# A change to a kernel

A Trainium2 kernel in Tile. Each change is traced through the code before it is run; then its result is given, and at the end why.

## The inputs

From the reference program:

~~~python
kernel_name = 'mk_rec_standalone_d1_rec_5d73a8'
def setup_inputs(seed: int = 0):
    np.random.seed(seed)
    _w = jnp.asarray
    def _rec_inputs():
        import jax
        import jax.numpy as jnp
        _rk = jax.random.key(seed)
        r_feat = -0.000292821 + 1.00034 * jax.random.normal(jax.random.fold_in(_rk, 1), (16384, 256), jnp.float32)
        r_bids = jax.random.randint(jax.random.fold_in(_rk, 2), (16384,), 0, 8, jnp.int32)
        return r_feat, r_bids
    r_feat, r_bids = _rec_inputs()
    def _L0_rec_setup():
        import jax, jax.numpy as jnp
        import numpy as np
        B = 8
        LMAX = 3072
        IN_DIM = 256
        RED = 8
        EPS = 1e-05
        NEG = -1000000000.0
        key = jax.random.key(seed)
        ks = jax.random.split(key, 8)
        N = 16384
        d = IN_DIM
        dqk = d // RED
        feat = jax.random.normal(ks[0], (N, d), jnp.float32)
        bids = jnp.sort(jax.random.randint(ks[1], (N,), 0, B)).astype(jnp.int32)
        s = 1.0 / np.sqrt(d)
        Wq = jax.random.normal(ks[2], (d, dqk), jnp.float32) * s
        Wk = jax.random.normal(ks[3], (d, dqk), jnp.float32) * s
        Wv = jax.random.normal(ks[4], (d, d), jnp.float32) * s
        Wt = jax.random.normal(ks[5], (d, d), jnp.float32) * s
        gamma = jnp.ones((d,), jnp.float32)
        beta = jnp.zeros((d,), jnp.float32)
        return {'feat': feat, 'bids': bids, 'Wq': Wq, 'Wk': Wk, 'Wv': Wv, 'Wt': Wt, 'gamma': gamma, 'beta': beta}
    _L0_rec_all = _L0_rec_setup()
    _L0_rec_in = {k: v for k, v in _L0_rec_all.items() if k in ('Wq', 'Wk', 'Wv', 'Wt', 'gamma', 'beta', )}
    del _L0_rec_all
    return {
        "r_feat": r_feat,
        "r_bids": r_bids,
        "L0_rec_Wq": _L0_rec_in["Wq"],
        "L0_rec_Wk": _L0_rec_in["Wk"],
        "L0_rec_Wv": _L0_rec_in["Wv"],
        "L0_rec_Wt": _L0_rec_in["Wt"],
        "L0_rec_gamma": _L0_rec_in["gamma"],
        "L0_rec_beta": _L0_rec_in["beta"],
    }
~~~

## The kernel

This version passes the check below. Parts that the changes do not touch are left out, as marked.

~~~python
from contextlib import ExitStack
import concourse.bass as bass
import concourse.tile as tile
from concourse import mybir
from concourse.bass import ds, ts
from concourse.masks import make_identity
from concourse._compat import with_exitstack
F32 = mybir.dt.float32
I32 = mybir.dt.int32
BF16 = mybir.dt.bfloat16
F16 = mybir.dt.float16
AF = mybir.ActivationFunctionType
# ... lines 13 to 16 left out
P = 128
NB = 8
LMAX = 3072
EPS = 1e-5
NEG = -1.0e9
CH = 512
CT = CH // P
CAP = (LMAX // CH + 1) * CH
FT = 6
FW = FT * P
LT = 3
# ... lines 28 to 42 left out
):
    nc = tc.nc
    N, D = feat.shape
    DQ = wq.shape[1]
    J = N // P
    DH = D // P
    assert J == P and N == P * J and DH == 2 and DQ == 32
    const = ctx.enter_context(tc.tile_pool(name="const", bufs=1))
# ... lines 51 to 55 left out
    ident = const.tile([P, P], F32, name="ident")
    make_identity(nc, ident)
    ones = const.tile([P, P], F32, name="ones")
# ... lines 59 to 63 left out
    eps_t = const.tile([P, 1], F32, name="eps_t")
    nc.vector.memset(eps_t, EPS)
    ridx = const.tile([P, J], I32, name="ridx")
    with ExitStack() as att:
        keep = att.enter_context(tc.tile_pool(name="keep", bufs=1))
        n_bc = keep.tile([P, NB], F32, name="n_bc")
# ... lines 70 to 73 left out
        wvt = keep.tile([P, DH, D], F32, name="wvt")
        with ExitStack() as prep:
            pp = prep.enter_context(tc.tile_pool(name="prep", bufs=1))
# ... lines 77 to 80 left out
            PS = LMAX // J
            bs_i = pp.tile([P, J], I32, name="bs_i")
            nc.vector.memset(bs_i, -1)
            nc.sync.dma_start(bs_i[0 : P - PS, :], bids2[PS:P, :])
            wv_sb = pp.tile([P, DH, D], F32, name="wv_sb")
            nc.scalar.dma_start(wv_sb, wv.rearrange("(h p) m -> p h m", p=P))
            wt_sb = pp.tile([P, DH, D], F32, name="wt_sb")
# ... lines 88 to 103 left out
            irow = pp.tile([P, P], F32, name="irow")
            iota_f(irow, [[1, P]], 0, 0, [P, P], "irow_i")
            pcol = pp.tile([P, 1], F32, name="pcol")
            iota_f(pcol, [[0, 1]], 0, 1, [P, 1], "pcol_i")
            ecol = pp.tile([P, NB], F32, name="ecol")
            iota_f(ecol, [[1, NB]], 0, 0, [P, NB], "ecol_i")
            iota_f(iota_r, [[1, CAP]], 0, 0, [P, CAP], "iota_r_i")
            tri = pp.tile([P, P], F32, name="tri")
# ... lines 112 to 114 left out
            wvT = pp.tile([P, DH, D], F32, name="wvT")
# ... lines 116 to 127 left out
            b_f = pp.tile([P, J], F32, name="b_f")
            nc.vector.tensor_copy(b_f, b_i)
            bs_f = pp.tile([P, J], F32, name="bs_f")
            nc.vector.tensor_copy(bs_f, bs_i)
            first = pp.tile([P, NB], F32, name="first")
# ... lines 133 to 135 left out
            less = pp.tile([NB, P], F32, name="less")
            hit = pp.tile([NB, P], F32, name="hit")
            mid = pp.tile([NB, 1], F32, name="mid")
            go = pp.tile([NB, 1], F32, name="go")
# ... lines 140 to 173 left out
            st_bc = pp.tile([P, NB], F32, name="st_bc")
# ... lines 175 to 194 left out
            below, above, neg, same = tmp("below"), tmp("above"), tmp("neg"), tmp("same")
# ... lines 196 to 214 left out
            cbeg = pp.tile([P, NB], F32, name="cbeg")
# ... lines 216 to 221 left out
            base, n1 = pp.tile([P, NB], F32, name="base"), pp.tile([P, NB], F32, name="n1")
# ... lines 223 to 275 left out
            part = tmp("part")
# ... lines 277 to 283 left out
        seg = att.enter_context(tc.tile_pool(name="seg", bufs=1))
        work = att.enter_context(tc.tile_pool(name="work", bufs=2))
# ... lines 286 to 290 left out
        acc = seg.tile([P, CT, D], F32, name="acc")
        den = seg.tile([P, CT], F32, name="den")
        nmax = seg.tile([P, CT], F32, name="nmax")
        for b in range(NB):
# ... lines 295 to 314 left out
            with tc.tile_pool(name=f"psA{b}", bufs=2, space=PSUM) as psA:
# ... lines 316 to 348 left out
            with tc.tile_pool(name=f"psB{b}", bufs=2, space=PSUM) as psB:
# ... lines 350 to 404 left out
    tt = [fin.tile([P, GT, D], F32, name=f"tt{g}") for g in range(J // GT)]
# ... lines 406 to 454 left out
class Op:
    __slots__ = (
        "n", "eng", "emit", "dma", "when", "seq", "waits", "needed", "bit", "val",
        "know", "slot", "loose", "carrier", "quiet",
    )
class Program:
# ... lines 461 to 471 left out
        self.when = None
# ... lines 473 to 476 left out
    def box(self, ap):
        name = ap.tensor.name
        pat = [tuple(x) for x in ap.ap]
        if name not in self.where:
            lo = ap.offset
            hi = lo + sum((n - 1) * s for s, n in pat) + 1
            return name, 0, 1, lo, hi
        space, base, elem = self.where[name]
# ... lines 485 to 503 left out
        o.eng, o.emit, o.dma, o.when = eng, emit, dma, self.when
        o.needed, o.bit, o.val, o.slot, o.carrier = False, None, 0, None, None
# ... lines 506 to 563 left out
        base = self.known[eng]
# ... lines 565 to 596 left out
    def register(self, eng, e, ap, hi, lo=0):
# ... lines 598 to 626 left out
        done, at = set(), {e: 0 for e in ENGINES}
# ... lines 628 to 638 left out
    def run(self):
# ... lines 640 to 648 left out
        def emit(e, o):
            for d in o.waits:
                if d.dma:
                    e.wait_ge(rings[d.eng][d.slot], d.val)
# ... lines 653 to 657 left out
            elif o.dma:
                i.then_inc(rings[o.eng][o.slot], 16)
            elif o.needed and o.when is None:
                i.then_inc(sems[o.eng], 1)
        def stream(eng):
            ops = order[eng]
            def go(e):
                k = 0
                while k < len(ops):
                    o = ops[k]
                    if o.when is None:
                        emit(e, o)
                        k += 1
                        continue
                    end = k
                    while end < len(ops) and ops[end].when == o.when:
                        end += 1
                    with e.If(self.regs[(eng, o.when[0])] > o.when[1]):
                        for x in ops[k:end]:
                            emit(e, x)
                    k = end
# ... lines 679 to 688 left out
        self.pg, self.when = pg, when
    def __enter__(self):
        self.old, self.pg.when = self.pg.when, self.when
    def __exit__(self, *_):
        self.pg.when = self.old
class Fast(Program):
    def given(self, e, k):
        return _Given(self, (e, k))
    def mm(self, out, lhsT, rhs, start=True, stop=True):
        return self.op(
            "PE", lambda e: e.matmul(out, lhsT, rhs, start=start, stop=stop, skip_group_check=True),
            [lhsT, rhs], [out],
        )
    def tr(self, out, in_, ident):
        return self.op("PE", lambda e: e.transpose(out, in_, ident), [in_, ident], [out])
# ... lines 704 to 708 left out
    def copy(self, eng, out, in_):
        if eng == "ACT":
            return self.op("ACT", lambda e: e.copy(out, in_), [in_], [out])
        return self.op(eng, lambda e: e.tensor_copy(out, in_), [in_], [out])
    def tt(self, out, a, b, op, eng="DVE"):
        return self.op(eng, lambda e: e.tensor_tensor(out, a, b, op), [a, b], [out])
    def ts(self, out, a, s1, op0, s2=None, op1=ALU.bypass, accum=None, eng="DVE"):
        more = [x for x in (s1, s2) if x is not None and not isinstance(x, (int, float))]
        outs = [out] if accum is None else [out, accum]
        return self.op(
            eng,
            lambda e: e.tensor_scalar(out, a, s1, s2, op0, op1, accum_out=accum)
            if accum is not None
            else e.tensor_scalar(out, a, s1, s2, op0, op1),
            [a, *more], outs,
        )
    def stt(self, out, a, s, b, op0, op1, accum=None):
        more = [s] if not isinstance(s, (int, float)) else []
        outs = [out] if accum is None else [out, accum]
        return self.op(
            "DVE",
            lambda e: e.scalar_tensor_tensor(out, a, s, b, op0, op1, accum_out=accum)
            if accum is not None
            else e.scalar_tensor_tensor(out, a, s, b, op0, op1),
            [a, b, *more], outs,
        )
    def red(self, out, in_, op=ALU.add):
        return self.op("DVE", lambda e: e.tensor_reduce(out, in_, AX.X, op), [in_], [out])
    def scan(self, out, a, b):
        return self.op(
            "DVE", lambda e: e.tensor_tensor_scan(out, a, b, 0.0, ALU.mult, ALU.add), [a, b], [out]
        )
    def recip(self, out, in_):
        return self.op("DVE", lambda e: e.reciprocal(out, in_), [in_], [out])
    def tr32(self, out, in_):
        return self.op("DVE", lambda e: e.transpose(out, in_), [in_], [out])
    def set(self, eng, out, value):
        return self.op(eng, lambda e: e.memset(out, value), [], [out])
    def iota(self, out, pattern, mult):
        return self.op(
            "POOL",
            lambda e: e.iota(
                out, pattern=pattern, base=0, channel_multiplier=mult, allow_small_or_imprecise_dtypes=True
            ),
            [], [out],
        )
    def dma(self, queue, out, in_, after=()):
        return self.op(queue, lambda e: e.dma_start(out, in_), [in_], [out], dma=True, after=after)
# ... lines 757 to 774 left out
def fast_path(nc, feat, bids, wq, wk, wv, wt, gamma, beta, out, bad):
    N, D = feat.shape
    DQ = wq.shape[1]
    J = N // P
    DH = D // P
    assert J == P and N == P * J and DH == 2 and DQ == 32
    GT = 8
    NG = J // GT
    NL = NB + 1
    TT = NB * FT
    QA, QB = 4 * P, 2 * P
    pg = Fast(nc)
# ... lines 787 to 806 left out
    xs = new("xs", [P, TT, D])
    tk = new("tk", [P, TT, D])
    hot = new("hot", [P, NG // 2, GT, P], BF16)
    pa, vs, q, k = [None] * 2, [None] * 2, [None] * 2, [None] * 2
    lm = new("lm", [P, NL, J + 3], BF16)
    ge = new("ge", [P, 2, FT * P], BF16)
    it16 = new("it16", [P, FT * P], F16)
# ... lines 814 to 816 left out
    vs[0] = new("vs0", [P, FT, D + 1])
# ... lines 818 to 820 left out
    vs[1] = new("vs1", [P, FT, D + 1])
    pb = new("pb", [P, FT, QB])
    w4, wvt = new("w4", [P, DH, P]), new("wvt", [P, DH, D])
# ... lines 824 to 828 left out
    ident, ones, irow = new("ident", [P, P]), new("ones", [P, P]), new("irow", [P, P])
    ones_n = new("ones_n", [P, P])
    acc = new("acc", [P, 2, D])
    by_reads = new("by_reads", [P, 3, P])
    ecat = new("ecat", [P, 2, D])
    xl, tl = new("xl", [P, LT, D]), new("tl", [P, LT, D])
# ... lines 835 to 841 left out
    pcol, pm, emod = new("pcol", [P, 1]), new("pm", [P, 1]), new("emod", [P, 1])
    ecol, rcol = new("ecol", [P, NB]), new("rcol", [P, FT])
    cbeg, cend, n_bc = new("cbeg", [P, NL]), new("cend", [P, NL]), new("n_bc", [P, NL])
    n_1 = new("n_1", [P, NL])
    later = new("later", [P, 2])
    mask, idx, idg = new("mask", [P, TT]), new("idx", [P, TT + LT], I32), new("idg", [P, TT + LT], I32)
    reads_r, rdens = new("reads_r", [P, TT]), new("rdens", [P, TT])
    jc, lr, pad = new("jc", [P, FT]), new("lr", [P, FT]), new("pad", [P, FT])
    xsum, negx, cqk, rc = new("xsum", [P, 2]), new("negx", [P, 2]), new("cqk", [P, 1]), new("rc", [P, 1])
    eidx, ridl, idxo = new("eidx", [P, 1], I32), new("ridl", [P, LT], I32), new("idxo", [P, LT], I32)
    eps_t, spot, spot2 = new("eps_t", [P, 1]), new("spot", [P, 1]), new("spot2", [P, 1])
    armf, arm = new("armf", [1, NB]), new("arm", [1, 2 * NB], I32)
    upto = new("upto", [1, NB], I32)
    tiles_i, writes = new("tiles_i", [1, NB], I32), new("writes", [1, 1], I32)
    gb = new("gb", [P, 2, 32])
# ... lines 857 to 864 left out
    both = new("both", [P, 2, 2, NB])
    we = new("we", [2 * NB, P])
    cnt_f, turn_of = new("cnt_f", [P, NL]), new("turn_of", [1, NG])
# ... lines 868 to 878 left out
    wv_sb, wt_sb, wvT = tmp("wv_sb", [P, DH, D]), tmp("wt_sb", [P, DH, D]), tmp("wvT", [P, DH, D])
    zt = tmp("zt", [P, D])
    b_i, bs_i = (tmp(x, [P, J], I32) for x in ("b_i", "bs_i"))
    tri, onesb, sm, sa, sc_ = (
        tmp("tri", [P, P], BF16), tmp("onesb", [P, P], BF16), tmp("sm", [P, P]), tmp("sa", [P, P]),
        tmp("sc", [P, P]),
    )
    bs_f, own0, own1, neg = (tmp(x, [P, J]) for x in ("bs_f", "own0", "own1", "neg"))
    nwi, wfl = tmp("nwi", [P, 2], I32), tmp("wfl", [P, 2])
    less, hit1, hit2, popc, stv, lowp = (
        tmp(x, [P, NB]) for x in ("less", "hit1", "hit2", "popc", "stv", "lowp")
    )
    graw = tmp("graw", [P, 2, 32])
    o3 = tmp("o3", [P, NB, J])
    m3, w3 = tmp("m3", [P, NB, J]), tmp("w3", [P, NB, J])
    br_i = tmp("br_i", [P, J], I32)
    b_f, br_f, tok, same, own = (tmp(x, [P, J]) for x in ("b_f", "br_f", "tok", "same", "own"))
    lose, reads, row = (tmp(x, [P, J]) for x in ("lose", "reads", "row"))
    pci = tmp("pci", [P, 1], I32)
    st_bc, st_lo, st_hi = (tmp(x, [P, NB]) for x in ("st_bc", "st_lo", "st_hi"))
# ... lines 899 to 903 left out
    grp, parts_i = tmp("grp", [1, NB]), tmp("parts_i", [P, 1], I32)
    room.enter_context(nc.sbuf_tensor("arena", [P, (end - start + 127) // 4], F32))
    bank = []
    for i in range(8):
        h = room.enter_context(nc.psum_tensor(f"ps{i}", [P, 512], F32))
        pg.place(h, f"PS{i}", 0, 4)
        bank.append(h)
    ps_s, ps_o, ps_m = bank[0:4], bank[4:6], bank[6:8]
    turn = [0]
    def nb():
        turn[0] += 1
        return ps_m[turn[0] % 2]
    ORDER = (0, 1, 2, 3, 4, 5, 6, 15, 14, 13, 12, 7, 8, 9, 10, 11)
    t_rows = nc.dram_tensor("t_rows", [NB * FW, D], F32, kind="Internal").ap()
    row_of = nc.dram_tensor("row_of", [N, 1], I32, kind="Internal").ap()
    reads_of = nc.dram_tensor("reads_of", [N, 1], F32, kind="Internal").ap()
    edge_of = nc.dram_tensor("edge_of", [N], BF16, kind="Internal").ap()
    def over_j(x, n=NB):
        return x.unsqueeze(2).to_broadcast([P, n, J])
    def over_e(x, n=NB):
        return x.unsqueeze(1).to_broadcast([P, n, J])
    def by_token(dst, x3):
        pg.red(dst, x3.rearrange("p e j -> p j e"))
# ... lines 927 to 968 stand in the diff
        pg.dma("SP", graw[s, 1, :], beta.rearrange("(c i) -> c i", i=32))
    def cast_bids():
        pg.copy("DVE", b_f[:], b_i[:])
    def prefix(lo, hi, ps=None):
        n = hi - lo
        ps = ps or nb()
# ... lines 975 to 994 stand in the diff
            pg.ts(mask[:, at_ : at_ + T], rcol[:, 0:T], n_1[:, e : e + 1], ALU.is_ge, NEG, ALU.mult)
            if e < NB - 2:
                pg.ts(reads_r[:, at_ : at_ + T], rcol[:, 0:T], n_bc[:, e : e + 1], ALU.is_lt)
    def list_half(e, h, ps):
        at_ = e * FT
        s3 = slice(3 * h, 3 * h + 3)
        pc = ps[:, 0 : 3 * (J + 3)].rearrange("p (t x) -> p t x", t=3)
        for t in range(3):
            for s in range(2):
                pg.mm(
                    pc[:, t, :], ge[:, s, (3 * h + t) * P : (3 * h + t + 1) * P], lm[:, e, :],
                    start=(s == 0), stop=(s == 1),
                )
        def col(c):
            return pc[:, :, J + c : J + c + 1].rearrange("p t x -> p (t x)")
        def finish():
            pg.tt(lr[:, s3], rcol[:, s3], col(0), ALU.subtract)
            pg.tt(lr[:, s3], lr[:, s3], col(1), ALU.subtract)
            for t in range(3):
                c = 3 * h + t
                pg.ts(
                    junk[t % 2][:], pc[:, t, 0:J], lr[:, c : c + 1], ALU.is_le, None, ALU.add,
                    accum=jc[:, c : c + 1],
                )
            pg.tt(jc[:, s3], jc[:, s3], pad[:, s3], ALU.add)
            pg.stt(idx[:, at_ + 3 * h : at_ + 3 * h + 3], col(2), float(J), jc[:, s3], ALU.mult, ALU.add)
            for t in range(3 * h, 3 * h + 3):
# ... lines 1022 to 1031 stand in the diff
            pg.gather(reads_r[:, m : m + 1], reads_of, idx[:, m : m + 1], N)
    def present(e, t):
        return ExitStack() if t < 4 else pg.given(e, t - 4)
    def into_xT(h, lo, hi, src):
        pg.act(xT[:, h, lo:hi], src, AF.Identity, bias=negx[:, h : h + 1])
    def xt_main(e, h):
        b = nb()
        for t in range(4):
            pg.tr(b[:, t * P : (t + 1) * P], xs[:, e * FT + t, h * P : (h + 1) * P], ident[:])
        into_xT(h, 0, QA, b[:])
    def xt_rest(e):
        b = nb()
        for t in range(4, 6):
            with present(e, t):
                for h in range(DH):
                    lo = h * QB + (t - 4) * P
                    pg.tr(b[:, lo : lo + P], xs[:, e * FT + t, h * P : (h + 1) * P], ident[:])
        with present(e, 4):
            for h in range(DH):
                into_xT(h, QA, QA + QB, b[:, h * QB : (h + 1) * QB])
    def project(e, c):
        b = nb()
        lo, n = c * QA, (QA if c == 0 else QB)
        for t in (None,) if c == 0 else (4, 5):
            at0, w = (0, QA) if t is None else ((t - 4) * P, P)
            with present(e, t or 0):
                for h in range(DH):
                    pg.mm(
                        b[:, at0 : at0 + w], w4[:, h, :], xT[:, h, lo + at0 : lo + at0 + w],
                        start=(h == 0), stop=(h == DH - 1),
                    )
        qe, ke = q[e % 2], k[e % 2]
        with present(e, 4 * c):
            pg.act(qe[0:96, lo : lo + n], b[0:96, 0:n], AF.Identity, bias=cqk[0:96, :])
            pg.act(qe[96:P, lo : lo + n], b[0:32, 0:n], AF.Identity, bias=cqk[0:32, :])
            for t in range(n // P):
                g = 32 * t
                pg.copy("DVE", ke[g : g + 32, c, :], b[96:P, t * P : (t + 1) * P])
    def values(e, c, only=None):
        b = nb()
        for i in range(2):
            t = 2 * c + i
            with present(e, t):
                for h in range(DH):
                    pg.mm(
                        b[:, i * D : (i + 1) * D], xT[:, h, t * P : (t + 1) * P], wvt[:, h, :],
                        start=(h == 0), stop=(h == DH - 1),
                    )
        with present(e, 2 * c):
            pg.copy("ACT", vs[e % 2][:, 2 * c : 2 * c + 2, 0:D], b[:].rearrange("p (t d) -> p t d", t=2))
    def scores(e, c, tiles):
        qe, ke = q[e % 2], k[e % 2]
        def bank_of(t, lo, w):
            at0 = lo + (QB if t >= 4 and c == 1 else 0)
            return ps_s[t % 4][:, at0 : at0 + w]
        def product(t, lo, w):
            g = slice(32 * (t % 4), 32 * (t % 4) + 32)
            pg.mm(bank_of(t, lo, w), ke[g, t // 4, :], qe[g, c * QA + lo : c * QA + lo + w])
        if c == 0:
            for t in tiles:
                with present(e, t):
                    product(t, 0, QA)
            for t in tiles:
                with present(e, t):
                    m = e * FT + t
                    pg.act(pa[e % 2][:, t, :], bank_of(t, 0, QA), AF.Exp, bias=mask[:, m : m + 1])
# ... lines 1098 to 1101 left out
        with pg.given(e, 1):
            for t in range(5):
                product(t, P, P)
            product(5, 0, QB)
        for k_, parts in ((0, [(t, 0, P) for t in range(5)]), (1, [(t, P, P) for t in range(5)] + [(5, 0, QB)])):
# ... lines 1107 to 1110 left out
    def attend(e, u):
        po = ps_o[u % 2]
        src, w = (pa[e % 2], u) if u < 4 else (pb, u - 4)
        for t in (0, 1, 2, 4, 5, 3):
            with present(e, max(t, u)):
                pg.mm(
                    po[:, 0 : D + 1], src[:, t, w * P : (w + 1) * P], vs[e % 2][:, t, :],
                    start=(t == 0), stop=(t == 3),
                )
    def attended(e, u):
        po = ps_o[u % 2]
        m = e * FT + u
        last = e == NB - 1
        with present(e, u if last else 0):
            pg.recip(rdens[:, m : m + 1], po[:, D : D + 1])
        if last and u >= 4:
            pg.set("DVE", spot2[:], 0.0)
        with present(e, u if last else 0):
            pg.act(tk[:, m, :], po[:, 0:D], AF.Identity, scale=rdens[:, m : m + 1])
            if last:
                pg.act(sq[m % 4][:], po[:, 0:D], AF.Square, scale=rdens[:, m : m + 1])
        if last and u >= 4:
            pg.copy("ACT", spot[:], ones[:, 0:1])
        if u in (3, 5):
            lo, n = (0, 4) if u == 3 else (4, 2)
            r = e * FW + lo * P
            pg.dma(
                "SP", t_rows[r : r + n * P, :].rearrange("(t p) d -> p t d", p=P),
                tk[:, e * FT + lo : e * FT + lo + n, :],
            )
    def mark(po):
        pg.mm(po[:, 510:511], ident[:], ones[:, 0:1])
    def square(e, u):
        m = e * FT + u
        pg.act(sq[m % 4][:], tk[:, m, :], AF.Square)
    def moments(e, u):
        m = e * FT + u
        one = reads_r[:, m : m + 1]
        pg.stt(acc[:, 0, :], tk[:, m, :], one, acc[:, 0, :], ALU.mult, ALU.add)
        pg.stt(acc[:, 1, :], sq[m % 4][:], one, acc[:, 1, :], ALU.mult, ALU.add)
# ... lines 1151 to 1193 stand in the diff
        pg.stt(own1[:], tok[:], st_hi[:, e : e + 1], own1[:], ALU.is_lt, ALU.mult)
        pg.stt(lose[:], tok[:], st_bc[:, e : e + 1], same[:], ALU.is_lt, ALU.mult)
# ... lines 1196 to 1239 stand in the diff
    values(0, 1)
    scores(0, 0, range(4, 6))
    values(0, 2)
# ... lines 1243 to 1249 stand in the diff
            if work:
                work.pop(0)()
    def everyone():
        def a():
            pg.tt(m3[:], over_e(b_f[:]), over_j(ecol[:]), ALU.is_equal)
        def b():
            pg.tt(w3[:], m3[:], over_j(st_bc[:]), ALU.mult)
        def c():
            by_token(pos[:], w3[:])
            pg.tt(pos[:], tok[:], pos[:], ALU.subtract)
        def d():
            pg.ts(below[:], pos[:], -float(LMAX), ALU.is_lt)
            pg.ts(above[:], pos[:], float(LMAX), ALU.is_ge)
            pg.ts(neg[:], pos[:], 0.0, ALU.is_lt)
            pg.tt(lose[:], neg[:], below[:], ALU.subtract)
            pg.tt(lose[:], lose[:], same[:], ALU.mult)
            pg.tt(own[:], below[:], above[:], ALU.add)
            pg.tt(own[:], own[:], lose[:], ALU.add)
# ... lines 1268 to 1279 stand in the diff
            def by_g(x):
                return x.unsqueeze(1).to_broadcast([1, NB, NG])
            pg.ts(g16[:], irow[0:1, 0:NG], float(GT * P), ALU.mult)
            pg.tt(gcmp[:], by_e(st_hi[0:1, :]), by_g(g16[:]), ALU.is_gt)
            pg.ts(g16[:], g16[:], float(GT * P), ALU.add)
            pg.tt(gcmp2[:], by_g(g16[:]), by_e(st_lo[0:1, :]), ALU.is_gt)
            pg.tt(gcmp[:], gcmp[:], gcmp2[:], ALU.mult)
            pg.tt(gcmp[:], gcmp[:], by_g(turn_of[:]), ALU.mult)
            pg.red(grp[:], gcmp[:], ALU.max)
            pg.ts(upto[:], grp[:], 1.0, ALU.max)
            pg.copy("DVE", armf[:], tiles_i[:])
            pg.red(grp[:, 0:1], armf[:])
            pg.ts(writes[:], grp[:, 0:1], float(4 * NB + LT), ALU.add, 16.0, ALU.mult)
            pg.ts(over[:, 0:NB], n_bc[:, 0:NB], float(FW), ALU.is_ge)
            pg.ts(over[:, NB:NL], n_bc[:, NB:NL], float(LW), ALU.is_ge)
        def h():
            pg.copy("DVE", br_f[:], br_i[:])
            pg.tt(reads[:], br_f[:], b_f[:], ALU.is_equal)
            pg.stt(reads[:], pos[:], 0.0, reads[:], ALU.is_ge, ALU.mult)
            pg.tt(reads[:], reads[:], own[:], ALU.add)
            pg.dma("SP", reads_of.rearrange("(p j) x -> p (j x)", j=J), reads[:])
        return [a, b, c, d, f, g, h, g2]
    def tables():
        def a():
            pg.ts(frow[:], ecol[:], float(FW), ALU.mult)
            pg.stt(gbase[:], frow[:], 1.0, cbeg[:, 0:NB], ALU.subtract, ALU.add)
            pg.tt(w3[:], lm[:, 0:NB, 0:J], over_j(gbase[:]), ALU.add)
# ... lines 1307 to 1309 left out
        def c():
            by_token(row[:], w3[:])
            pg.copy("DVE", row_i[:], row[:])
            pg.dma("SP", row_of.rearrange("(p j) x -> p (j x)", j=J), row_i[:])
            pg.ts(row1[:], row[:], 1.0, ALU.add)
            pg.tt(row1[:], row1[:], own[:], ALU.mult)
        def side_row(side, a_, c_):
            def go():
                pg.ts(at1[:], pos[:], float(a_), ALU.is_equal)
                pg.stt(at2[:], pos[:], float(c_), at1[:], ALU.is_equal, ALU.add)
                pg.tt(at2[:], at2[:], row1[:], ALU.mult)
                pg.tt(w3[:], m3[:], over_e(at2[:]), ALU.mult)
                pg.red(both[:, 0, side, :], w3[:])
            return go
        def side_count(side, off):
            def go():
                pg.tt(w3[:], m3[:], over_e(off), ALU.mult)
                pg.red(both[:, 1, side, :], w3[:])
            return go
        def g():
            ps = ps_s[3]
            pg.mm(ps[:, 0 : 2 * NB], ones[:], both[:, 0, :, :].rearrange("p s e -> p (s e)"))
            pg.mm(ps[0 : 2 * NB, 256 : 256 + P], both[:, 1, :, :].rearrange("p s e -> p (s e)"), ones[:])
            e_ps = ps[:, 0 : 2 * NB].rearrange("p (s e) -> p s e", s=2)
            pg.ts(edge[:], e_ps, 0.0, ALU.is_equal)
            pg.stt(zrow[:], frow[:], 1.0, n_bc[:, 0:NB], ALU.add, ALU.add)
# ... lines 1336 to 1338 left out
            pg.ts(we[:], ps[0 : 2 * NB, 256 : 256 + P], 1.0 / N, ALU.mult)
            pg.ts(parts_i[:], pci[:], 2 * NB - 1, ALU.bitwise_and)
            pg.copy("DVE", emod[:], parts_i[:])
            pg.ts(parts_i[:], pci[:], 6 * NB, ALU.bitwise_and)
            pg.ts(later[:, 0:1], parts_i[:], float(2 * NB), ALU.is_ge, -1.0, ALU.mult)
            pg.ts(later[:, 1:2], parts_i[:], float(4 * NB), ALU.is_ge, -1.0, ALU.mult)
            pg.stt(
                pick[:], irow[:, 0 : 2 * NB], emod[:], edge[:].rearrange("p s e -> p (s e)"),
                ALU.is_equal, ALU.mult, accum=ecf[:],
            )
            pg.ts(zrow[:, 0:1], ecf[:], float((NB - 1) * FW), ALU.is_gt, float(N), ALU.mult)
            pg.stt(eidx[:], ecf[:], 1.0, zrow[:, 0:1], ALU.subtract, ALU.add)
        def h():
            pg.ts(at1[:], b_f[:], 99.0, ALU.subtract)
            pg.tt(at2[:], at1[:], below[:], ALU.mult)
            pg.stt(at1[:], at1[:], float(NB), above[:], ALU.add, ALU.mult)
            pg.stt(at_h[:], at2[:], 99.0, at1[:], ALU.add, ALU.add)
            pg.dma("SP", edge_of.rearrange("(p j) -> p j", j=J), at_h[:])
        def i():
            ed = edge[:].rearrange("p s e -> p (s e)").unsqueeze(1).to_broadcast([P, NB, 2 * NB])
            for u in range(FT):
                pg.ts(
                    sel[:, u, :].rearrange("p (r c) -> p r c", r=NB), ed, float((NB - 1) * FW + 1), ALU.subtract,
                    rcol[:, u : u + 1], ALU.is_equal,
# ... lines 1363 to 1365 left out
    def others():
        pg.ts(idxo[:], idx[:, TT : TT + LT], float(LMAX), ALU.add)
        for t in range(LT):
            pg.gather(ridl[:, t : t + 1], row_of, idxo[:, t : t + 1], N)
        for t in range(LT):
            pg.gather(xl[:, t, :], feat, idx[:, TT + t : TT + t + 1], N, track=False)
        for t in range(LT):
            pg.gather(tl[:, t, :], t_rows[0 : (NB - 2) * FW, :], ridl[:, t : t + 1], (NB - 2) * FW)
    def one_hot():
        C = NG // 2
        def part(c):
            def go():
                x = eb[c % 2]
                pg.set("DVE", x[:], 99.0)
                for r in range(2):
                    pg.dma(
                        "SP", x[64 * r : 64 * r + 6 * NB, :],
                        edge_of[ORDER[2 * c + r] * GT * P : (ORDER[2 * c + r] + 1) * GT * P].unsqueeze(0).to_broadcast(
                            [6 * NB, GT * P]
                        ),
                    )
            def end():
                pg.ts(hot[:, c, :, :], eb[c % 2][:].rearrange("e (p i) -> e i p", i=GT), emod[:], ALU.is_equal)
            return go, end
        ps = [part(c) for c in range(C)]
        todo = [ps[0][0]]
        for c in range(C):
            if c + 1 < C:
# ... lines 1394 to 1406 stand in the diff
        pg.dma("SP", fb[i % NF][:], feat3[ORDER[i]], after)
    def repeated(t):
        pg.act(ecat[:, 1, :], tl[:, t, :], AF.Square)
# ... lines 1410 to 1426 stand in the diff
        if e == 2:
            work.extend(one_hot())
            work.append(choose)
        ahead = e + 2
        LTs = FT if ahead < NB else LT
        for u in range(FT):
            if ahead <= NB and u == 0:
                first = list_half(ahead, 0, ps_s[2])
            attend(e, u)
            if ahead <= NB and u == 0:
# ... lines 1437 to 1443 stand in the diff
                values(n, 0)
            if u == 5:
                values(n, 1)
            attended(e, u)
            if u == 0:
                if ahead <= NB and LTs == FT:
                    second()
                if ahead == NB:
                    others()
                xt_main(n, 0)
                xt_main(n, 1)
            if u == 1:
                xt_rest(n)
                project(n, 0)
                scores(e, 1, None)
            if u == 3:
                project(n, 1)
                scores(n, 0, range(4))
            if u == 4:
                scores(n, 0, range(4, 6))
            if u == 5:
                values(n, 2)
            for x in ready:
                moments(*x)
# ... lines 1468 to 1473 left out
            if e == 0 and u in (1, 5):
                pg.copy("ACT", spot[:], ones[:, 0:1])
# ... lines 1476 to 1484 left out
            if e == 4 and u == 3:
                pg.set("POOL", tk[:, TT - 2 : TT, :], 0.0)
                pg.register("POOL", "writes", writes[:], 16 * (6 * NB + LT), 16 * (4 * NB + LT))
                for e_ in range(NB):
                    pg.register("POOL", ("g", e_), upto[0:1, e_ : e_ + 1], NG, 1)
                    pg.register("POOL", e_, tiles_i[0:1, e_ : e_ + 1], 2)
    slot(99)
# ... lines 1492 to 1496 left out
    edges = pg.gather(ecat[:, 0, :], t_rows[0 : (NB - 1) * FW, :], eidx[:], (NB - 1) * FW)
    def choose_rows(u):
        with present(e, u):
            pg.mm(b_e[:, 0:D], sel[:, u, :], tk[:, e * FT + u, :], start=False, stop=(u == 3))
    for u in range(4):
        attend(e, u)
        if u == 3:
            pg.mm(b_e[:, 0:D], ident[:], ecat[:, 0, :], start=True, stop=False)
# ... lines 1505 to 1582 left out
    def finish(w):
        pg.op("SP", lambda e: e.sem_inc(done, 1), [], [], after=[w])
# ... lines 1585 to 1627 left out
    for e in range(NB):
        pg.op("POOL", lambda x, e=e: (x.wait_ge(done, 1), x.wait_ge(done, pg.regs[("POOL", ("g", e))])), [], [])
# ... lines 1630 to 1637 left out
    pg.op("POOL", lambda x: x.wait_ge(done, NG), [], [], quiet=True)
# ... lines 1639 to 1645 left out
    first, last = min(s.num for s in held), max(s.num for s in held)
    assert (pg.loose.num, pg.done.num) == (first, first + 1)
    nc.gpsimd.sem_clear(range(first + 2, last + 1))
    nc.gpsimd.wait_ge(pg.loose, pg.regs[("POOL", "writes")])
    nc.gpsimd.sem_inc(pg.done, 1)
    nc.gpsimd.dma_reset(range(first, last + 1))
    nc.gpsimd.sem_clear(range(first, first + 2))
# ... lines 1653 to 1696 left out
~~~

## The check

Each version is built for the chip and then run in the instruction-level simulator with its race detector on. The run must end, and the outputs must be finite and agree with the reference within bounds. A version can fail by a data race, a semaphore race, a deadlock, NaN or inf, wrong values, a read of memory that it has not written, or a refusal by the build. The simulator fills memory that was never written with NaN and refuses most reads of bytes that still belong to an earlier tile. Tile gives a tile its slot at its first write; tiles of one tag take their slots in the order in which the code first writes them, while other ready work may be reordered; a deadlock over slots is found when the kernel is built.

## Change 1, to the kernel above

~~~diff
--- before.py
+++ after.py
@@ -927,42 +927,57 @@
     bids2 = bids.rearrange("(p j) -> p j", j=J)
     PS = LMAX // J
     pg.dma("SP", b_i[:], bids2)
-    for h in range(1):
-        pg.dma("ACT", wv_sb[:], wv.rearrange("(h p) m -> p h m", p=P))
-        pg.dma("ACT", wt_sb[:], wt.rearrange("(h p) m -> p h m", p=P))
-    for g in range(3):
-        pg.dma("ACT", w4[:, :, g * DQ : (g + 1) * DQ], wq.rearrange("(h p) m -> p h m", p=P))
-    pg.dma("ACT", w4[:, :, 3 * DQ : 4 * DQ], wk.rearrange("(h p) m -> p h m", p=P))
+    pg.dma("SP", w4[:, :, 0:DQ], wq.rearrange("(h p) m -> p h m", p=P))
+    pg.dma("SP", w4[:, :, 3 * DQ : 4 * DQ], wk.rearrange("(h p) m -> p h m", p=P))
+    pg.dma("ACT", wv_sb[:], wv.rearrange("(h p) m -> p h m", p=P))
+    pg.dma("ACT", wt_sb[:], wt.rearrange("(h p) m -> p h m", p=P))
     pg.iota(irow[:], [[1, P]], 0)
     pg.iota(pcol[:], [[0, 1]], 1)
+    pg.iota(pci[:], [[0, 1]], 1)
+    pg.iota(ecol[:], [[1, NB]], 0)
+    pg.set("POOL", zt[:], 0.0)
+    pg.iota(rcol[:], [[P, FT]], 1)
     pg.iota(it16[:], [[1, FT * P]], 0)
-    pg.iota(rcol[:], [[P, FT]], 1)
-    pg.iota(ecol[:], [[1, NB]], 0)
     pg.iota(tok[:], [[1, J]], J)
-    pg.iota(pci[:], [[0, 1]], 1)
-    pg.set("DVE", zt[:], 0.0)
+    pg.set("DVE", ones[:], 1.0)
     pg.set("DVE", onesb[:], 1.0)
-    pg.set("DVE", ones[:], 1.0)
-    pg.ts(pm[:], pcol[:], float(PS), ALU.is_lt)
-    pg.ts(tri[:], irow[:], pcol[:], ALU.is_gt)
-    pg.ts(ident[:], irow[:], pcol[:], ALU.is_equal)
     pg.set("DVE", bs_i[96:P, :], -1)
     pg.set("DVE", br_i[0:32, :], -1)
+    pg.ts(tri[:], irow[:], pcol[:], ALU.is_gt)
+    pg.ts(pm[:], pcol[:], float(PS), ALU.is_lt)
     pg.copy("DVE", lm[:, :, J + 2 : J + 3], pcol[:].unsqueeze(1).to_broadcast([P, NL, 1]))
-    pg.set("DVE", reads_r[:], 0.0)
-    pg.set("DVE", eps_t[:], EPS)
-    pg.set("DVE", ones_n[:], 1.0 / N)
-    pg.set("DVE", rdens[:], 1.0)
+    pg.ts(nwi[:, 0:1], pci[:], -1, ALU.mult)
+    pg.tt(nwi[:, 0:1], nwi[:, 0:1], pci[:], ALU.bitwise_and)
+    pg.copy("DVE", wfl[:, 0:1], nwi[:, 0:1])
+    pg.tt(wfl[:, 1:2], pcol[:], wfl[:, 0:1], ALU.subtract)
+    pg.tt(wfl[:, 0:1], pcol[:], wfl[:, 0:1], ALU.add)
+    pg.ts(sa[:], irow[:], pcol[:], ALU.is_ge)
+    pg.stt(sm[:], irow[:], wfl[:, 0:1], sa[:], ALU.is_lt, ALU.mult)
+    pg.ts(sc_[:], irow[:], wfl[:, 1:2], ALU.is_ge)
+    pg.tt(sm[:], sm[:], sc_[:], ALU.subtract)
+    pg.tt(sm[:], sm[:], sa[:], ALU.add)
     for eng in ENGINES:
         pg.leave(eng)
-    def zero_fill(e):
-        pg.dma("SP", xs[:, e * FT : (e + 1) * FT, :], zt[:].unsqueeze(1).to_broadcast([P, FT, D]))
-    zero_fill(0)
+    def blank(h):
+        for b in bank[h]:
+            pg.copy(
+                "ACT", b[:].rearrange("p (n c) -> p n c", n=4), ones[:].unsqueeze(1).to_broadcast([P, 4, P])
+            )
+    def zero_rows(e):
+        pg.copy("ACT", xs[:, e * FT : (e + 1) * FT, :], zt[:].unsqueeze(1).to_broadcast([P, FT, D]))
+    blank(slice(4, 6))
+    zero_rows(0)
+    blank(slice(0, 4))
+    for g in (1, 2):
+        pg.copy("ACT", w4[:, :, g * DQ : (g + 1) * DQ], w4[:, :, 0:DQ])
+    zero_rows(1)
     pg.dma("SP", bs_i[0 : P - PS, :], bids2[PS:P, :])
     pg.dma("SP", br_i[PS:P, :], bids2[0 : P - PS, :])
-    for e in range(1, NB):
-        zero_fill(e)
-    pg.set("DVE", graw[:], 0.0)
+    pg.set("POOL", reads_r[:], 0.0)
+    pg.set("POOL", eps_t[:], EPS)
+    pg.set("POOL", ones_n[:], 1.0 / N)
+    pg.set("POOL", rdens[:], 1.0)
+    pg.set("POOL", graw[:], 0.0)
     for i in range(4):
         s = slice(32 * i, 32 * i + NB)
         pg.dma("SP", graw[s, 0, :], gamma.rearrange("(c i) -> c i", i=32))
@@ -975,20 +990,27 @@
         last = lm[:, lo:hi, J - 1 : J].rearrange("p e x -> p (e x)")
         pg.mm(ps[:, 0:n], tri[:], last)
         pg.mm(ps[:, n : 2 * n], onesb[:], last)
-        pg.copy("DVE", cbeg[:, lo:hi], ps[:, 0:n])
-        pg.copy("DVE", n_bc[:, lo:hi], ps[:, n : 2 * n])
-        pg.ts(n_1[:, lo:hi], ps[:, n : 2 * n], 1.0, ALU.max)
-        pg.tt(cend[:, lo:hi], cbeg[:, lo:hi], last, ALU.add)
-        head = lm[:, lo:hi, J : J + 1].rearrange("p e x -> p (e x)")
-        rest = lm[:, lo:hi, J + 1 : J + 2].rearrange("p e x -> p (e x)")
-        pg.copy("DVE", head, cbeg[:, lo:hi])
-        pg.tt(rest, cbeg[:, lo:hi], head, ALU.subtract)
-        up = min(hi, NB)
-        pg.ts(armf[:, lo:up], n_bc[0:1, lo:up], 4.0 * P, ALU.is_ge)
-        pg.stt(tiles_i[:, lo:up], n_bc[0:1, lo:up], 5.0 * P, armf[:, lo:up], ALU.is_ge, ALU.add)
-    def list_tests(e, T):
-        pg.ts(ge[:, 0, 0 : T * P], it16[:, 0 : T * P], cbeg[:, e : e + 1], ALU.is_ge)
-        pg.ts(ge[:, 1, 0 : T * P], it16[:, 0 : T * P], cend[:, e : e + 1], ALU.is_ge, -1.0, ALU.mult)
+        def first():
+            head = lm[:, lo:hi, J : J + 1].rearrange("p e x -> p (e x)")
+            rest = lm[:, lo:hi, J + 1 : J + 2].rearrange("p e x -> p (e x)")
+            pg.copy("DVE", cbeg[:, lo:hi], ps[:, 0:n])
+            pg.copy("DVE", head, cbeg[:, lo:hi])
+            pg.tt(cend[:, lo:hi], cbeg[:, lo:hi], last, ALU.add)
+            pg.tt(rest, cbeg[:, lo:hi], head, ALU.subtract)
+        def then():
+            pg.copy("DVE", n_bc[:, lo:hi], ps[:, n : 2 * n])
+            pg.ts(n_1[:, lo:hi], ps[:, n : 2 * n], 1.0, ALU.max)
+        def last_():
+            up = min(hi, NB)
+            pg.ts(armf[:, lo:up], n_bc[0:1, lo:up], 4.0 * P, ALU.is_ge)
+            pg.stt(tiles_i[:, lo:up], n_bc[0:1, lo:up], 5.0 * P, armf[:, lo:up], ALU.is_ge, ALU.add)
+        return first, then, last_
+    def list_tests(e, T, part=None):
+        if part != 1:
+            pg.ts(ge[:, 0, 0 : T * P], it16[:, 0 : T * P], cbeg[:, e : e + 1], ALU.is_ge)
+            pg.ts(ge[:, 1, 0 : T * P], it16[:, 0 : T * P], cend[:, e : e + 1], ALU.is_ge, -1.0, ALU.mult)
+        if part == 0:
+            return
         pg.ts(pad[:, 0:T], rcol[:, 0:T], n_bc[:, e : e + 1], ALU.is_ge, float(N), ALU.mult)
         if e < NB:
             at_ = e * FT
@@ -1022,10 +1044,6 @@
                 if e < NB:
                     pg.gather(xs[:, at_ + t, :], feat, idx[:, at_ + t : at_ + t + 1], N, track=False)
         return finish
-    def make_list(e, T):
-        list_tests(e, T)
-        for h in range(T // 3):
-            list_half(e, h, nb())()
     def gather_reads(e):
         for t in range(FT):
             m = e * FT + t
@@ -1151,43 +1169,50 @@
     cast_bids()
     pg.ts(own0[:], b_f[:], 0.0, ALU.is_equal, pm[:], ALU.mult)
     pg.scan(lm[:, 0, 0:J], ones[:], own0[:])
-    prefix(0, 1)
-    list_tests(0, FT)
-    list_half(0, 0, nb())()
-    pg.ts(nwi[:, 0:1], pci[:], -1, ALU.mult)
-    pg.tt(nwi[:, 0:1], nwi[:, 0:1], pci[:], ALU.bitwise_and)
-    pg.copy("DVE", wfl[:, 0:1], nwi[:, 0:1])
-    pg.tt(wfl[:, 1:2], pcol[:], wfl[:, 0:1], ALU.subtract)
-    pg.tt(wfl[:, 0:1], pcol[:], wfl[:, 0:1], ALU.add)
-    pg.ts(sa[:], irow[:], pcol[:], ALU.is_ge)
-    pg.stt(sm[:], irow[:], wfl[:, 0:1], sa[:], ALU.is_lt, ALU.mult)
-    pg.ts(sc_[:], irow[:], wfl[:, 1:2], ALU.is_ge)
-    pg.tt(sm[:], sm[:], sc_[:], ALU.subtract)
-    pg.tt(sm[:], sm[:], sa[:], ALU.add)
-    list_half(0, 1, nb())()
+    first, then, last_ = prefix(0, 1)
     pg.ts(less[:], ecol[:], b_f[:, 0:1], ALU.is_gt)
-    ps = nb()
-    pg.mm(ps[:, 0:NB], sm[:], less[:])
-    pg.mm(ps[:, NB : NB + 1], sm[:], ones[:, 0:1])
-    pg.ts(popc[:, 0:1], ps[:, NB : NB + 1], 7.0, ALU.add, 0.5, ALU.mult)
-    pg.ts(hit1[:], ps[:, 0:NB], popc[:, 0:1], ALU.is_equal)
-    ps = nb()
-    pg.mm(ps[:, 0:NB], b_f[:], hit1[:])
-    pg.tt(less[:], ps[:, 0:NB], ecol[:], ALU.is_lt)
-    ps = nb()
-    pg.mm(ps[:, 0:NB], sm[:], less[:])
-    pg.ts(hit2[:], ps[:, 0:NB], popc[:, 0:1], ALU.is_equal)
+    sA, sB = ps_o
+    pg.mm(sA[:, 0:NB], sm[:], less[:])
+    pg.mm(sB[:, 256:257], sm[:], ones[:, 0:1])
+    first()
+    list_tests(0, FT, 0)
+    h0 = list_half(0, 0, nb())
+    then()
+    pg.ts(popc[:, 0:1], sB[:, 256:257], 7.0, ALU.add, 0.5, ALU.mult)
+    pg.ts(hit1[:], sA[:, 0:NB], popc[:, 0:1], ALU.is_equal)
+    pg.mm(sB[:, 0:NB], b_f[:], hit1[:])
+    h1 = list_half(0, 1, nb())
+    list_tests(0, FT, 1)
+    h0()
+    pg.tt(less[:], sB[:, 0:NB], ecol[:], ALU.is_lt)
+    pg.ts(ident[:], irow[:], pcol[:], ALU.is_equal)
+    def wv_turned(m):
+        b = bank[m]
+        for h in range(DH):
+            pg.tr(b[:, h * P : (h + 1) * P], wv_sb[:, h, m * P : (m + 1) * P], ident[:])
+        pg.copy("ACT", wvT[:, m, :], b[:, 0:D])
+    def wv_wt(h):
+        b = bank[2 + h]
+        for m in range(DH):
+            pg.mm(b[:, 0:D], wvT[:, m, h * P : (h + 1) * P], wt_sb[:, m, :], start=(m == 0), stop=(m == 1))
+        pg.copy("ACT", wvt[:, h, :], b[:, 0:D])
+    pg.mm(sA[:, 0:NB], sm[:], less[:])
+    wv_turned(0)
+    wv_turned(1)
+    h1()
+    pg.ts(hit2[:], sA[:, 0:NB], popc[:, 0:1], ALU.is_equal)
     pg.ts(lowp[:], less[:], pcol[:], ALU.add)
     pg.tt(lowp[:], lowp[:], hit2[:], ALU.mult)
     pg.ts(stv[:], hit1[:], pcol[:], ALU.mult, float(J), ALU.mult)
     pg.tt(stv[:], stv[:], lowp[:], ALU.add)
-    ps = nb()
-    pg.mm(ps[:, 0:NB], ones[:], stv[:])
-    pg.copy("DVE", st_bc[:], ps[:, 0:NB])
+    wv_wt(0)
+    pg.mm(sB[:, 0:NB], ones[:], stv[:])
+    pg.copy("DVE", bs_f[:], bs_i[:])
+    pg.tt(same[:], bs_f[:], b_f[:], ALU.is_equal)
+    pg.copy("DVE", st_bc[:], sB[:, 0:NB])
     pg.ts(st_lo[:], st_bc[:], -float(LMAX), ALU.add)
     pg.ts(st_hi[:], st_bc[:], float(LMAX), ALU.add)
-    pg.copy("DVE", bs_f[:], bs_i[:])
-    pg.tt(same[:], bs_f[:], b_f[:], ALU.is_equal)
+    zero_rows(2)
     def owners(e):
         pg.ts(own1[:], b_f[:], float(e), ALU.is_equal)
         pg.stt(own1[:], tok[:], st_lo[:, e : e + 1], own1[:], ALU.is_ge, ALU.mult)
@@ -1196,44 +1221,53 @@
         pg.tt(lose[:], lose[:], own1[:], ALU.mult)
         pg.tt(own1[:], own1[:], lose[:], ALU.subtract)
         pg.scan(lm[:, e, 0:J], ones[:], own1[:])
-        prefix(e, e + 1)
+    bx = [bank[0], bank[1]]
+    def turned(t):
+        for h in range(DH):
+            pg.tr(bx[h][:, t * P : (t + 1) * P], xs[:, t, h * P : (h + 1) * P], ident[:])
+    last_()
     owners(1)
-    make_list(1, FT)
+    turned(0)
+    for h in range(DH):
+        pg.red(xsum[:, h : h + 1], bx[h][:, 0:P])
+    wv_wt(1)
+    turned(1)
+    first, then, last_ = prefix(1, 2)
+    pg.ts(rc[:], n_bc[:, 0:1], float(P), ALU.min, 1.0, ALU.max)
+    pg.recip(rc[:], rc[:])
+    pg.ts(negx[:], xsum[:], rc[:], ALU.mult, -1.0, ALU.mult)
+    first()
+    list_tests(1, FT, 0)
+    turned(2)
+    for h in range(DH):
+        pg.mm(sA[:, 0:1], w4[:, h, :], negx[:, h : h + 1], start=(h == 0), stop=(h == 1))
+    for h in range(DH):
+        into_xT(h, 0, QB, bx[h][:, 0:QB])
+    h0, h1 = list_half(1, 0, ps_s[2]), list_half(1, 1, ps_s[3])
+    turned(3)
+    then()
+    list_tests(1, FT, 1)
+    pg.ts(cqk[:], sA[:, 0:1], -1.0, ALU.mult)
+    for h in range(DH):
+        into_xT(h, QB, QA, bx[h][:, QB:QA])
+    h0()
     for eng in ("PE", "ACT", "DVE"):
         pg.register(eng, 0, tiles_i[0:1, 0:1], 2)
-    for m in range(DH):
-        b = nb()
-        for h in range(DH):
-            pg.tr(b[:, h * P : (h + 1) * P], wv_sb[:, h, m * P : (m + 1) * P], ident[:])
-        pg.copy("ACT", wvT[:, m, :], b[:, 0:D])
-    for h in range(DH):
-        b = nb()
-        for m in range(DH):
-            pg.mm(b[:, 0:D], wvT[:, m, h * P : (h + 1) * P], wt_sb[:, m, :], start=(m == 0), stop=(m == 1))
-        pg.copy("ACT", wvt[:, h, :], b[:, 0:D])
-    pg.tr32(gb[:].rearrange("p s i -> p (s i)"), graw[:].rearrange("p s i -> p (s i)"))
-    for b in bank[0:6]:
-        pg.set("DVE", b[:], 1.0)
-    for i in range(2):
-        pg.set("DVE", vs[i][:, :, D : D + 1], 1.0)
-    pg.set("DVE", acc[:], 0.0)
-    pg.ts(rc[:], n_bc[:, 0:1], float(P), ALU.min, 1.0, ALU.max)
-    pg.recip(rc[:], rc[:])
-    bx = [nb(), nb()]
-    for t in range(4):
-        for h in range(DH):
-            pg.tr(bx[h][:, t * P : (t + 1) * P], xs[:, t, h * P : (h + 1) * P], ident[:])
-    for h in range(DH):
-        pg.red(xsum[:, h : h + 1], bx[h][:, 0:P])
-    pg.ts(negx[:], xsum[:], rc[:], ALU.mult, -1.0, ALU.mult)
-    for h in range(DH):
-        into_xT(h, 0, QA, bx[h][:])
-    b = nb()
-    for h in range(DH):
-        pg.mm(b[:, 0:1], w4[:, h, :], negx[:, h : h + 1], start=(h == 0), stop=(h == 1))
-    pg.ts(cqk[:], b[:, 0:1], -1.0, ALU.mult)
     project(0, 0)
     xt_rest(0)
+    h1()
+    last_()
+    for i in range(2):
+        pg.set("POOL", vs[i][:, :, D : D + 1], 1.0)
+    pg.set("POOL", acc[:], 0.0)
+    pg.set("POOL", xl[:], 0.0)
+    pg.set("POOL", tl[:], 0.0)
+    pg.set("POOL", ridl[:], NB * FW)
+    pg.set("POOL", ecat[:], 0.0)
+    for i, g in enumerate(ORDER):
+        pg.set("POOL", turn_of[:, g : g + 1], float(i + 1))
+    for e in range(3, NB):
+        pg.dma("SP", xs[:, e * FT : (e + 1) * FT, :], zt[:].unsqueeze(1).to_broadcast([P, FT, D]))
     values(0, 0)
     scores(0, 0, range(4))
     project(0, 1)
@@ -1243,7 +1277,13 @@
     mark(ps_o[0])
     pg.copy("ACT", spot[:], ones[:, 0:1])
     owners(2)
-    list_tests(2, FT)
+    first, then, last_ = prefix(2, 3)
+    first()
+    list_tests(2, FT, 0)
+    then()
+    list_tests(2, FT, 1)
+    last_()
+    pg.tr32(gb[:].rearrange("p s i -> p (s i)"), graw[:].rearrange("p s i -> p (s i)"))
     work = []
     def slot(n=1):
         for _ in range(n):
@@ -1268,12 +1308,12 @@
             pg.ts(own[:], own[:], -1.0, ALU.mult, 1.0, ALU.add)
         def f():
             pg.tt(o3[:], m3[:], over_e(own[:]), ALU.mult)
-            for e in range(3, NB):
+            for e in range(4, NB):
                 pg.scan(lm[:, e, 0:J], ones[:], o3[:, e, :])
             pg.scan(lm[:, NB, 0:J], ones[:], lose[:])
         def g():
-            prefix(3, NL, ps_s[3])
-            list_tests(3, FT)
+            for go in prefix(4, NL, ps_s[3]):
+                go()
         def g2():
             def by_e(x):
                 return x.unsqueeze(2).to_broadcast([1, NB, NG])
@@ -1394,13 +1434,6 @@
                 todo.append(ps[c + 1][0])
             todo.append(ps[c][1])
         return todo
-    def fill_rows():
-        for i, g in enumerate(ORDER):
-            pg.set("POOL", turn_of[:, g : g + 1], float(i + 1))
-        pg.set("DVE", xl[:], 0.0)
-        pg.set("DVE", tl[:], 0.0)
-        pg.set("DVE", ridl[:], NB * FW)
-        pg.set("DVE", ecat[:], 0.0)
     feat3 = feat.rearrange("(g p i) d -> g p i d", p=P, i=GT)
     out3 = out.rearrange("(g p i) d -> g p i d", p=P, i=GT)
     def group_in(i, after=()):
@@ -1410,17 +1443,20 @@
         pg.tt(acc[:, 0, :], acc[:, 0, :], tl[:, t, :], ALU.add)
         pg.tt(acc[:, 1, :], acc[:, 1, :], ecat[:, 1, :], ALU.add)
     lag, ready = [], []
-    plan_of = {(0, u): n for u, n in enumerate((0, 1, 2, 1, 1, 1))}
-    for e in range(1, NB - 1):
-        for u in range(FT):
-            plan_of[(e, u)] = 1 if e > 3 else int(u in ((0, 2, 4) if e == 1 else (0, 2, 3, 5)))
-    work.extend(everyone())
+    steps = {0: (1, 2, 3, 4, 5), 1: (0, 1, 2, 4, 5), 2: (0, 2, 3, 5), 3: (0, 1, 2, 3, 5)}
+    def third():
+        owners(3)
+        first, then, last_ = prefix(3, 4, ps_s[3])
+        first()
+        then()
+        last_()
+        list_tests(3, FT)
+    todo = everyone()
+    work.extend([*todo[0:2], third, *todo[2:]])
     for e in range(NB - 1):
         n = e + 1
         for eng in ("PE", "ACT", "DVE"):
             pg.register(eng, n, tiles_i[0:1, n : n + 1], 2)
-        if e == 0:
-            fill_rows()
         if e == 1:
             todo, choose = tables()
             work.extend(todo)
@@ -1437,7 +1473,7 @@
                 first()
                 if LTs == FT:
                     second = list_half(ahead, 1, ps_s[3])
-            slot(plan_of[(e, u)])
+            slot(int(u in steps.get(e, range(FT))))
             if u == 4 and e + 3 <= NB and e:
                 list_tests(e + 3, FT if e + 3 < NB else LT)
             if u == 4:
~~~

### Trace

1. The diff, hunk by hunk.
- 927: `w4` is loaded once for Wq and once for Wk on SP, and groups 1 and 2 are copied on ACT. The `sm` build moves up. New `blank` has ACT fill PSUM banks 4, 5, then 0 to 3, with ones. New `zero_rows` has ACT zero `xs` for e = 0, 1. Several memsets move to POOL. `ident` is removed here.
- 975: `prefix` returns `first`, `then`, `last_`, of which `first` and `then` read its PSUM bank later. `list_tests` gets two parts.
- 1022: `make_list` is removed.
- 1151: the search uses `sA, sB = ps_o` (banks 4, 5). `ident` is written here. `wv_turned` uses banks 0, 1 and `wv_wt` banks 2, 3. `zero_rows(2)` is added.
- 1196: `owners` loses its `prefix`. `bx` is banks 0, 1. The late DVE fill of banks 0 to 5 with 1.0 is removed. The zero DMAs for e = 3 to 7 move later, and the `fill_rows` sets move to POOL.
- 1243: `prefix(2, 3)` is split, and `tr32` moves.
- 1268: scans and `prefix` start at 4, and `list_tests(3, FT)` leaves `g`.
- 1394: `fill_rows` is removed.
- 1410 and 1437: `third` and `steps` replace `plan_of`.

2. Ordering model. `Program.op` takes read and write lists and emits `e.wait_ge` for `o.waits`. The lines that compute the waits (506 to 596) are left out. Tracked accesses are taken in written order, so the places to test are deferred reads, untracked gathers, conditional blocks and PSUM contents.

3. Does `nb()` overwrite a bank before a deferred read? `nb()` returns bank 7 on odd turns and bank 6 on even turns.
- Turn 1, bank 7: `prefix(0, 1)` writes columns 0:2. `first()` reads column 0.
- Turn 2, bank 6: `h0`'s matmuls. `then()` then reads bank 7 column 1.
- Turn 3, bank 7: `h1`'s matmuls, written after `then()`.
- `h0()` and `h1()` both run before `prefix(1, 2)` takes turn 4, bank 6.
- `first()` and `then()` read bank 6 before `project(0, 0)` (turn 5, bank 7) and `xt_rest(0)` (turn 6, bank 6).
- `prefix(2, 3)` and `third` read with no `nb()` in between.

Every read precedes the reuse.

4. Banks 0 to 3 in the prologue.
- `wv_turned(m)` writes bank m, and ACT copies it out before `turned(0)` writes the same bank.
- `wv_wt(0)` and `wv_wt(1)` are copied out of banks 2 and 3 before `list_half(1, 0, ps_s[2])` and `list_half(1, 1, ps_s[3])`.
- `h0()` and `h1()` finish before `scores(0, 0, range(4))`.
- `pg.red` reads `bx[h][:, 0:P]` on DVE while `turned(1)` writes columns 128:256 of the same bank. The Trainium skill, "PSUM — Partial Sum Buffer", states that two engines collide on one bank and quadrant even at disjoint columns. Whether `box` widens a PSUM access to its bank lies in lines 485 to 503, which are left out. No printed line settles this, so it stays a risk.

5. Accumulation flags. `sA[:, 0:NB]`, `sB[:, 256:257]` and `sB[:, 0:NB]` are single matmuls with `start=True`, which clears bits and not data. `popc` reads column 256 before `sB` is written again. The `cqk` group on `sA[:, 0:1]` is two adjacent matmuls after `hit2` has read `sA`. No two groups interleave in a bank.

6. First writes.
- `ident` is written before `wv_turned(0)`, its first printed reader.
- `ones` precedes `blank`, and `zt` precedes `zero_rows(0)`.
- `pci`, `pcol` and `irow` precede `sm`.
- `negx` precedes `into_xT`, and `cqk` precedes `project(0, 0)`.
- `list_tests(e, FT, 1)` needs `n_bc` and `n_1`, and it follows `then()` for e = 0, 1, 2.
- `pad` for e = 0 is consumed by `h0()` and `h1()` before part 1 for e = 1 rewrites it.
- `tiles_i[:, 0]` comes from `last_()` before `pg.register(eng, 0, ...)`, and `tiles_i[:, 1]` before the loop.
- `graw` is zeroed before its DMAs, and the POOL sets precede their readers.
- The POOL operands are all SBUF, and ACT writes fp32 into PSUM, so both are legal.

7. Zero fills against `track=False` gathers. `zero_rows(0)`, `zero_rows(1)` and `zero_rows(2)` precede `h0()` for segment 0, `h0()` for segment 1, and the loop. The DMAs for e = 3 to 7 precede `list_half(3, ...)` at e = 1. The body of `gather` (757 to 774) is left out, so what it waits on cannot be read. Only written order is established.

8. The work queue.
- The list is a, b, third, c, d, f, g, h, g2.
- e = 0 has slots at u = 1 to 5, which run a, b, third, c, d. e = 1 runs f at u = 0, g at u = 1, h at u = 2, and g2 at u = 4.
- `third` at (0, 3) writes bank 3 after `second()` at u = 0 and before `scores(1, 0, range(4))`.
- Its `list_tests(3, FT)` rewrites `ge` and `pad` after segment 2 has consumed them.
- `third` overwrites `lose` before d recomputes it for f.
- `g` at (1, 1) follows `second()` and precedes `list_tests(4, FT)` at (1, 4). `tiles_i[:, 3]` is ready for e = 2.
- `scores(e, 1, None)` at u = 1 uses bank 3 after the slot, and `third` comes at u = 3, after that call.

The order holds.

9. What did the removed late fill supply? Reads wider than their conditional writes take stale PSUM.
- Segment 0 owns tokens with bid 0 in partitions below 24, about 3072 / 8 = 384. That is under `4.0 * P`, so `tiles_i` is 0 and tiles 4 and 5 are skipped.
- `attended(e, u)` for u = 4, 5 is unconditional unless `last`. It takes `recip` of `po[:, 256]`, and `tk` reads `po[:, 0:D]`.
- In that case `po` holds the results of u = 2 and u = 3 from the same bank, which are finite with a positive denominator.
- Under `given(e, 0)`, the Exp parts read only columns listed per tile.
- Banks 0 to 5 are fully written by `blank`. Afterwards they hold transposed `xs`, products and list counts, all finite.
- Bank 5 column 256 holds the `popc` product, and `attend(e, 1)` overwrites it with `start=(t == 0)` before any reciprocal.
- Stale list counts in banks 2 and 3 are large enough to overflow Exp, but `scores(0, 0, range(4))` rewrites columns 0:512 of banks 0 to 3 first.

No NaN source appears.

10. `pg.leave`. The new ACT work sits after it, and the `sm` build before it. Its body is left out.

11. Weighing. No printed line gives a certain fault. Banks, first writes and the work order all close. The open risks are the PSUM bank sharing of step 4 and the zero fills against untracked gathers of step 7, and either would show as a data race. The riskiest access that the printed lines decide is the deferred read of bank 7 in `then()`. It is closed by `then()` standing before `h1 = list_half(0, 1, nb())`. The forecast is a pass.

Verdict before the run: it passes the check (chance of passing: 66 in 100).

### Result

The version passed the check. It also gave the right result on a Trainium2 chip.

## Why change 1 passed

A near version failed with a data race:

~~~text
RaceCondition: Serialization hazard (Pool instruction with Q7 core 6 writing SBUF partitions 96-111 then Pool instruction with Q7 core 0 writing SBUF partitions 96-111): the earlier instruction is Pool instruction #12 and engine Pool is only synchronized with Pool instructions through #4 when the current instruction issues; two Q7 cores both reading, or both writing, the same 16 SBUF partitions at the same time can corrupt data and hang the Pool engine (seen on trn2 hardware). Make the Pool engine wait for the earlier instruction's completion before it issues the current one.
Earlier instruction:
[cut]
~~~

From that version to this one:

~~~diff
--- before.py
+++ after.py
@@ -939,9 +939,9 @@
     pg.iota(rcol[:], [[P, FT]], 1)
     pg.iota(it16[:], [[1, FT * P]], 0)
-    pg.set("POOL", bs_i[96:P, :], -1)
-    pg.set("POOL", br_i[0:32, :], -1)
     pg.iota(tok[:], [[1, J]], J)
     pg.set("DVE", ones[:], 1.0)
     pg.set("DVE", onesb[:], 1.0)
+    pg.set("DVE", bs_i[96:P, :], -1)
+    pg.set("DVE", br_i[0:32, :], -1)
     pg.ts(tri[:], irow[:], pcol[:], ALU.is_gt)
     pg.ts(pm[:], pcol[:], float(PS), ALU.is_lt)
~~~

The change moves many memsets from DVE to POOL. That holds because the two partial-partition memsets stay on DVE: `pg.set("DVE", bs_i[96:P, :], -1)` and `pg.set("DVE", br_i[0:32, :], -1)`.

In the near version both stood on POOL, after `pg.iota(it16[:], ...)`. The message states the rule: two Q7 cores writing the same 16 SBUF partitions at once need a wait. It names core 6 writing partitions 96-111 in Pool instruction #12, then core 0 writing them, with Pool synchronized only through #4.

The likely pair is the full-partition `it16` iota, where core 6 owns 6 × 16 = 96 to 111, and the `bs_i[96:P, :]` memset, which core 0 likely serves because it starts at partition 96. The tensors differ, so likely no data dependency ordered them. `br_i[0:32, :]` does not reach those partitions, so the message does not show that it had to stay on DVE.

The Trainium skill, "GPSIMD Engine Reference", confirms that consecutive Pool instructions are no barrier between cores. The write-write hazard comes from the message. The near version on a chip is not run.

The printed POOL writes kept all start at partition 0, such as `zt[:]`, `graw[:]` and `vs[i][:, :, D : D + 1]`.

The trace in hindsight. Step 6 missed the deciding risk. It cleared the POOL moves only as SBUF operands and never tested partition ranges, though the message turns on which core writes partitions 96-111; that the start partition picks the core is inferred. The `bs_i` memset staying on DVE went unremarked.

Steps 3 and 8 recount correctly: turns 1 to 6 give banks 7, 6, 7, 6, 7, 6, and the slot order holds. Steps 2, 4, 7 and 10 rested on left-out lines, as did the columns that step 9 gives for the Exp parts. The pass settles the bank sharing of step 4 and the zero fills of step 7 as far as the race detector goes. The correct chip run is consistent with that.

To carry over. When a memset moves to POOL, check its partition range as well as its memory: a write starting at a nonzero partition, such as `bs_i[96:P, :]`, can put another Q7 core on partitions that an earlier, unwaited Pool instruction is still writing, even in a different tensor.
